# A change to a kernel

A Trainium2 kernel in raw Bass. Each change is traced through the code before it is run; then its result is given, and at the end why.

## The inputs

From the reference program:

~~~python
kernel_name = 'mk_decoder_postln_d1_seqx_r2_c735e5'
~~~

The reference program's inputs, by name, type and shape:

~~~text
x: float32 [16, 224, 512]
ctx_1024: float32 [16, 750, 512]
L0_attn_Wq: float32 [32, 32]
L0_attn_Wk: float32 [32, 32]
L0_attn_Wv: float32 [32, 32]
L0_attn_Wu: float32 [512, 512]
L0_attn_bu: float32 [512]
L0_xattn_Wq: float32 [512, 512]
L0_xattn_bq: float32 [512]
L0_xattn_Wk: float32 [512, 512]
L0_xattn_bk: float32 [512]
L0_xattn_Wv: float32 [512, 512]
L0_xattn_bv: float32 [512]
L0_ffn_wf: float32 [512, 512]
L0_ffn_uf: float32 [512, 512]
L0_ffn_bf: float32 [512]
L0_ffn_wi: float32 [512, 512]
L0_ffn_ui: float32 [512, 512]
L0_ffn_bi: float32 [512]
L0_ffn_wc: float32 [512, 512]
L0_ffn_uc: float32 [512, 512]
L0_ffn_bc: float32 [512]
L0_ffn_wo: float32 [512, 512]
L0_ffn_uo: float32 [512, 512]
L0_ffn_bo: float32 [512]
L0_ffn_in_c: float32 [512]
~~~

## The kernel

This version passes the check below. Parts that the changes do not touch are left out, as marked.

~~~python
from contextlib import ExitStack
import numpy as np
import concourse.bass as bass
from concourse import mybir
F32 = mybir.dt.float32
F32R = mybir.dt.float32r
BF16 = mybir.dt.bfloat16
ALU = mybir.AluOpType
ACT = mybir.ActivationFunctionType
AX = mybir.AxisListType
B, T, D = 16, 224, 512
H, C = 16, 32
TC = 2
R = T // TC
KC = D // 128
TX = 750
XC, XR = 6, 125
XH = TX // 2
G = 4
NG = H // G
NEG = -1.0e30
EPS = 1e-5
def wait(eng, sem, value):
    if not (isinstance(value, int) and value <= 0):
        eng.wait_ge(sem, value)
def within(n, end):
    return not isinstance(n, int) or 0 <= n < end
def load_weight(sp, buffer, landed, dram):
    sp.dma_start(buffer[:], dram.rearrange("(k p) e -> p k e", p=128)).then_inc(landed, 16)
def self_attention(nc, io, x1, raw, raw_in):
    with ExitStack() as ctx:
        def sb(name, shape, dt=F32):
            return ctx.enter_context(nc.sbuf_tensor("a_" + name, shape, dt))
        def sem(name):
            return ctx.enter_context(nc.semaphore("a_" + name))
        identity = sb("identity", [128, 128])
        identity_b = sb("identity_b", [R, R], BF16)
        mask = sb("mask", [R, 2, R], BF16)
        wq4 = sb("wq4", [C, G, C])
        wk4 = sb("wk4", [C, G, C])
# ... lines 41 to 44 left out
        w_lo = sb("w_lo", [128, KC, D], F32R)
        bu_raw = sb("bu_raw", [128, D])
        bu_split = sb("bu_split", [128, D], F32R)
        two_rows = sb("two_rows", [128, R])
# ... lines 49 to 60 stand in the diff
        yt_lo = sb("yt_lo", [128, 2, NG, T], F32R)
        r = sb("r", [R, TC, D])
        stats = sb("stats", [R, TC, 6])
        mv = sb("mv", [R, TC, 2])
# ... lines 65 to 68 left out
        ps_s = ctx.enter_context(nc.psum_tensor("a_ps_s", [128, G, 512], F32))
        ps_t = ctx.enter_context(nc.psum_tensor("a_ps_t", [128, 2, 512], F32))
        ps_w = ctx.enter_context(nc.psum_tensor("a_ps_w", [128, 512], F32))
# ... lines 72 to 77 left out
        prep_id = sem("prep_id")
        prep_mm = sem("prep_mm")
        prep_act = sem("prep_act")
# ... lines 81 to 86 stand in the diff
        max_done = sem("max_done")
        exp_done = sem("exp_done")
# ... lines 89 to 95 stand in the diff
        wu_done = sem("wu_done")
        r_done = sem("r_done")
        stats_done = sem("stats_done")
        mv_done = sem("mv_done")
        veps_done = sem("veps_done")
        rstd_done = sem("rstd_done")
        xn_done = sem("xn_done")
# ... lines 103 to 110 stand in the diff
        @block.sync
        def _(sp):
            def columns(b, odd):
                if not within(b, B):
                    return
                wait(sp, s_done, 2 * NG * (b - 1))
                sp.dma_start(xt[:, odd, :, :], io["xt"][b].rearrange("(g p) t -> p g t", p=128)).then_inc(xt_in[odd], 16)
# ... lines 118 to 125 stand in the diff
                sp.wait_ge(xn_done, TC * (b + 1))
# ... lines 127 to 134 stand in the diff
            columns(0, 0)
            load_weight(sp, wu_raw, wu_in, io["wu_t"])
            sp.wait_ge(const_ready, 1)
            for g in range(G):
                sp.dma_start(wv_diag[C * g:C * g + C, C * g:C * g + C], io["wv"]).then_inc(diag_in, 16)
# ... lines 140 to 153 stand in the diff
        def _(pe):
            pe.wait_ge(const_ready, 8)
            pe.wait_ge(w_in, 2 * G * 16)
            pe.matmul(ps_z[:, 0:128], wq4[:, :, :], wk4[:, :, :], start=True, stop=True).then_inc(prep_mm, 1)
            def z(m, odd, j, landed):
                if not within(m, PAIRS):
                    return
                wait(pe, xt_in[odd], 16 * landed)
# ... lines 162 to 164 left out
            def s(n, m, odd, g, half):
                if not within(n, STEPS):
# ... lines 167 to 171 left out
                for h in heads:
                    rows = slice(C * h, C * h + C)
                    pe.matmul(ps_s[0:R, h, 0:T], zs[rows, g, R:T], xt[rows, odd, g, :], start=True, stop=False, skip_group_check=True)
                for h in heads:
                    rows = slice(C * h, C * h + C)
                    pe.matmul(ps_s[0:R, h, T:T + R], zs[rows, g, 0:R], xt[rows, odd, g, 0:R], start=False, stop=False,
                              skip_group_check=True)
# ... lines 179 to 198 stand in the diff
                for h in range(G):
                    pe.matmul(ps_z[C * h:C * h + C, 0:T], xrow[:, odd, 0, 128 * g + C * h:128 * g + C * h + C], pt0[:, g % 2, h, :],
                              start=True, stop=False, skip_group_check=True)
                for h in range(G):
# ... lines 203 to 223 stand in the diff
            pe.wait_ge(diag_in, 4 * 16)
            for k in range(KC):
                if k >= 2:
                    pe.wait_ge(prep_dve, k - 1)
                pe.matmul(ps_s[:, k % 2, :], wv_diag[:], wu_raw[:, k, :], start=True, stop=True).then_inc(prep_mm, 1)
            pe.wait_ge(prep_dve, KC + 1)
            def steps(i, odd):
# ... lines 231 to 258 stand in the diff
            act.wait_ge(const_ready, 8)
            for g in range(G):
                own = slice(C * g, C * g + C)
                a = act.activation(a_diag[own, own], ps_z[own, C * g:C * g + C], ACT.Copy, scale=float(D) ** -0.5)
            a.then_inc(prep_act, 1)
# ... lines 264 to 275 stand in the diff
                if not within(n, STEPS):
                    return
                if g == 0:
# ... lines 279 to 284 stand in the diff
                wait(act, z_done, m + 1)
                wait(act, s_done, 4 * (m - 1))
                act.activation(zs[:, 2 * j:2 * j + 2, :], ps_z[:, 0:2 * T], ACT.Copy).then_inc(zc_done, 1)
            z_copy(0, 0)
            for k in range(KC):
                act.wait_ge(prep_mm, 2 + k)
                act.activation(w_hi[:, k, :], ps_s[:, k % 2, :], ACT.Copy).then_inc(prep_act, 1)
            act.activation(two_rows_r[:], two_rows[:], ACT.Copy).then_inc(prep_act, 1)
            act.wait_ge(bu_in, 32)
            act.activation(bu_split[:], bu_raw[:], ACT.Copy).then_inc(prep_act, 1)
            def steps(b, odd):
                for g in range(NG):
                    n = NG * b + g
# ... lines 298 to 308 stand in the diff
                for odd in range(2):
                    steps(2 * i + odd, odd)
            for b in range(B - 2, B + 1):
                steps(b, b % 2)
        @block.vector
        def _(dve):
            def smax(n, g, half):
                if not within(n, STEPS):
# ... lines 317 to 319 left out
                dve.tensor_reduce(nmax[:, g % 2, 1, heads], ps_s[0:R, heads, 0:T], AX.X, ALU.max, negate=True)
                dve.tensor_reduce(nmax[:, g % 2, 0, heads], ps_s[0:R, heads, T:T + R], AX.X, ALU.max, negate=True).then_inc(max_done, 1)
            def inverse(n, g):
                if not within(n, STEPS):
                    return
                wait(dve, exp_done, 2 * (n + 1))
                wait(dve, norm_done, 2 * (n - 1))
                dve.reciprocal(rinv[:, g % 2, :, :], rsum[:, g % 2, :, :]).then_inc(rinv_done, 1)
            def pt_copy(n, g, unit):
                if not within(n, STEPS):
# ... lines 330 to 347 stand in the diff
                for c in range(TC):
                    wait(dve, r_done, TC * b + c + 1)
                    dve.bn_stats(stats[:, c, :], r[:, c, :]).then_inc(stats_done, 1)
                for c in range(TC):
                    dve.wait_ge(prep_act, 1)
                    wait(dve, stats_done, TC * b + c + 1)
                    dve.bn_aggr(mv[:, c, :], stats[:, c, :]).then_inc(mv_done, 1)
                wait(dve, mv_done, TC * (b + 1))
                dve.tensor_scalar(veps[:, :, 0], mv[:, :, 1], EPS, None, ALU.add).then_inc(veps_done, 1)
            def norm(b):
                if not within(b, B):
                    return
                wait(dve, rstd_done, b + 1)
                wait(dve, stored, 16 * b)
                for c in range(TC):
                    dve.tensor_scalar(xn[:, c, :], r[:, c, :], mv[:, c, 0:1], rstd[:, c, :], ALU.subtract, ALU.mult)\
                       .then_inc(xn_done, 1)
            for k in range(KC):
                dve.wait_ge(prep_act, 2 + k)
                dve.tensor_tensor(w_lo[:, k, :], ps_s[:, k % 2, :], w_hi[:, k, :], ALU.subtract).then_inc(prep_dve, 1)
# ... lines 368 to 400 stand in the diff
            pool.memset(wv_diag[:], 0.0).then_inc(const_ready, 1)
            pool.memset(bu_raw[:], 0.0).then_inc(const_ready, 1)
            pool.memset(a_diag[:], 0.0).then_inc(const_ready, 1)
            pool.memset(two_rows[:], 0.0).then_inc(const_ready, 1)
            pool.memset(identity[:], 1.0).then_inc(const_ready, 1)
# ... lines 406 to 408 left out
            pool.affine_select(out=identity[:], in_=identity[:], compare_op=ALU.is_equal, fill=0.0, base=0,
                               pattern=[[-1, 128]], channel_multiplier=1).then_inc(prep_id, 1)
            pool.affine_select(out=mask[:], in_=mask[:], compare_op=ALU.is_ge, fill=NEG, base=0,
# ... lines 412 to 417 left out
            pool.tensor_copy(identity_b[:], identity[0:R, 0:R]).then_inc(const_ready, 1)
            pool.wait_ge(const_ready, 8)
            def normalise(n, g):
                if not within(n, STEPS):
                    return
                wait(pool, rinv_done, n + 1)
                for c, p, w in ((1, p1, T), (0, p0, R)):
                    inv = rinv[:, g % 2, c, :].rearrange("p (h a) -> p h a", a=1).to_broadcast((R, G, w))
                    pool.tensor_tensor(p[:, g % 2, :, :], p[:, g % 2, :, :], inv, ALU.mult).then_inc(norm_done, 1)
            def power(b):
                if not within(b, B):
                    return
                wait(pool, veps_done, b + 1)
                wait(pool, xn_done, TC * b)
                pool.tensor_tensor(rstd[:], veps[:], mhalf[:], ALU.pow).then_inc(rstd_done, 1)
                wait(pool, rstd_done, b + 1)
            def steps(b):
# ... lines 435 to 441 stand in the diff
            with pool.Fori(3, B - 1) as b:
# ... lines 443 to 449 stand in the diff
            return ctx.enter_context(nc.sbuf_tensor("x_" + name, shape, dt))
        def sem(name):
            return ctx.enter_context(nc.semaphore("x_" + name))
        identity = sb("identity", [128, 128])
# ... lines 454 to 498 left out
        ps_s = ctx.enter_context(nc.psum_tensor("x_ps_s", [128, 4, 512], F32))
        ps_g = ctx.enter_context(nc.psum_tensor("x_ps_g", [128, 2, 512], F32))
        ps_h = ctx.enter_context(nc.psum_tensor("x_ps_h", [128, 2, 512], F32))
# ... lines 502 to 531 left out
        pt_done = sem("pt_done")
# ... lines 533 to 538 left out
        r_done = sem("r_done")
# ... lines 540 to 549 left out
        def _(sp):
            def loads(b):
# ... lines 552 to 556 left out
                sp.dma_start(ct_raw[:], io["ct"][b].rearrange("(k p) t -> p k t", p=128)).then_inc(ct_in, 16)
                if within(b - 3, B):
                    store(b - 3)
                wait(sp, cxl_done, XC * b)
                sp.dma_start(cx_raw[:], io["cx"][b].rearrange("(c p) d -> p c d", p=XR)).then_inc(cx_in, 16)
            def store(b):
                sp.wait_ge(xn_done, TC * (b + 1))
                sp.dma_start(x2[b].rearrange("(c p) d -> p c d", p=R), xn[:]).then_inc(stored, 16)
            sp.dma_start(bv_all[:], io["xbv"].rearrange("(a d) -> a d", a=1).to_broadcast((R, D))).then_inc(bias_in, 16)
            with nc.allow_non_contiguous_dma(reason="biases by partition"):
                sp.dma_start(bq[:], io["xbq"].rearrange("(k p a) -> p k a", p=128, a=1)).then_inc(bias_in, 16)
                sp.dma_start(bk[:], io["xbk"].rearrange("(k p a) -> p k a", p=128, a=1)).then_inc(bias_in, 16)
# ... lines 569 to 571 left out
            for i, name in enumerate(("wf_t", "wi_t", "wc_t")):
                load_weight(sp, raw[i], raw_in[i], io[name])
            with sp.Fori(3, B) as b:
                loads(b)
            for b in range(B - 3, B):
                store(b)
            sp.wait_ge(stored, 16 * B)
        @block.tensor
        def _(pe):
            pe.wait_ge(raw_in[0], 16)
            pe.wait_ge(raw_in[1], 16)
            for dk in range(KC):
                for k in range(KC):
                    mm = pe.matmul(ps_s[:, dk, :], wq[:, k, 128 * dk:128 * dk + 128], wk[:, k, :], start=(k == 0), stop=(k == KC - 1))
                mm.then_inc(prep_mm, 1)
# ... lines 587 to 593 left out
            for k in range(KC):
                mm = pe.matmul(ps_h[0:R, 0, 0:1], bk_all[:, k, :], bq[:, k, :], start=(k == 0), stop=(k == KC - 1))
            mm.then_inc(prep_mm, 1)
# ... lines 597 to 599 left out
            def x1_turn(b):
                wait(pe, x1_in, 16 * (b + 1))
                wait(pe, otl_done, b - 1)
                for k in range(KC):
                    for c in range(TC):
                        mm = pe.transpose(ps_g[:, k // 2, (k % 2) * T + c * R:(k % 2) * T + c * R + R],
                                          x1_raw[:, c, 128 * k:128 * k + 128], identity[0:R, 0:R])
                mm.then_inc(x1t_done, 1)
            def p_turn(b):
                wait(pe, exp_done, TC * (b + 1))
                for j in range(XC):
                    for c in range(TC):
                        mm = pe.transpose(ps_s[0:XR, j // 2, (j % 2) * T + c * R:(j % 2) * T + c * R + R],
                                          p[:, c, XR * j:XR * j + XR], identity[0:R, 0:R])
                mm.then_inc(pt_done, 1)
            def zt(b):
                wait(pe, x1tl_done, b + 1)
                wait(pe, r_done, TC * (b - 1))
                for ck in range(KC):
                    i = 0
                    for m, x in ((m_hi, x1t_hi), (m_lo, x1t_hi), (m_hi, x1t_lo)):
                        for k in range(KC):
                            mm = pe.matmul(pair(ps_h, ck), m[:, k, 128 * ck:128 * ck + 128], x[:, k, :],
                                           start=(i == 0), stop=(i == 3 * KC - 1))
                            i += 1
                mm.then_inc(zt_done, 1)
            def ot(b):
# ... lines 627 to 629 left out
                for dk in range(KC):
                    i = 0
                    for v, q in ((cx_hi, pt_hi), (cx_lo, pt_hi), (cx_hi, pt_lo)):
                        for j in range(XC):
                            mm = pe.matmul(pair(ps_g, dk), v[:, j, 128 * dk:128 * dk + 128], q[:, j, :],
                                           start=(i == 0), stop=(i == 3 * XC - 1))
                            i += 1
                mm.then_inc(ot_done, 1)
            def s(b):
# ... lines 639 to 641 left out
                for c in range(TC):
                    i = 0
                    for z, x in ((zt_hi, ct_hi), (zt_hi, ct_lo), (zt_lo, ct_hi)):
                        for k in range(KC):
                            for half in range(2):
                                mm = pe.matmul(ps_s[0:R, 2 * c + half, 0:XH + 1], z[:, k, c * R:c * R + R],
                                               x[:, k, half * XH:half * XH + XH + 1], start=(i == 0), stop=(i == 3 * KC - 1))
                            i += 1
                    mm.then_inc(s_done, 1)
            def out(b):
                wait(pe, otl_done, b + 1)
                wait(pe, ztl_done, min(b + 2, B) if isinstance(b, int) else b + 2)
                for c in range(TC):
                    i = 0
                    for y, w in ((ot_hi, wv_hi), (ot_hi, wv_lo), (ot_lo, wv_hi)):
                        for k in range(KC):
                            mm = pe.matmul(ps_h[0:R, c, :], y[:, k, c * R:c * R + R], w[:, k, :],
                                           start=(i == 0), stop=(i == 3 * KC - 1))
                            i += 1
                    mm.then_inc(out_done, 1)
            def step(b):
                if within(b - 1, B):
                    p_turn(b - 1)
                if within(b, B):
                    zt(b)
                if within(b - 1, B):
                    ot(b - 1)
                if within(b, B):
                    s(b)
                if within(b + 1, B):
                    x1_turn(b + 1)
                if within(b - 1, B):
                    out(b - 1)
            x1_turn(0)
            for b in range(2):
                step(b)
            with pe.Fori(2, B - 1) as b:
                step(b)
            step(B - 1)
            step(B)
        @block.scalar
        def _(act):
            act.wait_ge(raw_in[2], 16)
            for dk in range(KC):
                act.activation(wv_hi[:, dk, :], wv[:, dk, :], ACT.Copy).then_inc(prep_hi, 1)
                act.wait_ge(prep_mm, dk + 1)
                act.activation(m_hi[:, dk, :], ps_s[:, dk, :], ACT.Copy).then_inc(prep_hi, 1)
            def x1th(b):
                wait(act, x1t_done, b + 1)
                wait(act, zt_done, b)
                act.activation(x1t_hi[:, 0:2, :], ps_g[:, 0, 0:2 * T], ACT.Copy)
                act.activation(x1t_hi[:, 2:4, :], ps_g[:, 1, 0:2 * T], ACT.Copy).then_inc(x1th_done, 1)
            def cth(b):
                wait(act, ct_in, 16 * (b + 1))
                wait(act, s_done, TC * b)
                for k in range(KC):
                    act.activation(ct_hi[:, k, 0:TX], ct_raw[:, k, :], ACT.Copy).then_inc(cth_done, 1)
            def pth(b):
                wait(act, pt_done, b + 1)
                wait(act, ot_done, b)
                for j in range(XC // 2):
                    a = act.activation(pt_hi[:, 2 * j:2 * j + 2, :], ps_s[0:XR, j, 0:2 * T], ACT.Copy)
                a.then_inc(pth_done, 1)
            def zth(b):
                wait(act, zt_done, b + 1)
                wait(act, s_done, TC * b)
                for k in range(KC):
                    a = act.activation(zt_hi[:, k, :], pair(ps_h, k), ACT.Identity, bias=zbias[:, k:k + 1])
                a.then_inc(zth_done, 1)
            def oth(b):
                wait(act, ot_done, b + 1)
                wait(act, out_done, TC * b)
                act.activation(ot_hi[:, 0:2, :], ps_g[:, 0, 0:2 * T], ACT.Copy)
                act.activation(ot_hi[:, 2:4, :], ps_g[:, 1, 0:2 * T], ACT.Copy).then_inc(oth_done, 1)
            def cxh(b):
                wait(act, cx_in, 16 * (b + 1))
                wait(act, ot_done, b)
                for j in range(XC):
                    act.activation(cx_hi[:, j, :], cx_raw[:, j, :], ACT.Copy).then_inc(cxh_done, 1)
            def exp(b):
                wait(act, pt_done, b)
                wait(act, rinv_done, b)
                for c in range(TC):
                    wait(act, shift_done, TC * b + c + 1)
                    act.activation(p[:, c, :].rearrange("p (a t) -> p a t", a=2), ps_s[0:R, 2 * c:2 * c + 2, 0:XH],
                                   ACT.Exp, bias=shift[:, c:c + 1], accum_out=rsum[:, c:c + 1]).then_inc(exp_done, 1)
            def step(b):
                if within(b - 1, B):
                    pth(b - 1)
                if within(b, B):
                    if not (isinstance(b, int) and b == 0):
                        cth(b)
                    zth(b)
                if within(b - 1, B):
                    oth(b - 1)
                if within(b, B):
                    cxh(b)
                    exp(b)
                if within(b + 1, B):
                    x1th(b + 1)
            cth(0)
            x1th(0)
            for b in range(2):
                step(b)
            with act.Fori(2, B - 1) as b:
                step(b)
            step(B - 1)
            step(B)
        @block.vector
        def _(dve):
            dve.wait_ge(made, 3)
            dve.wait_ge(bias_in, 48)
            for k in range(KC):
                dve.tensor_scalar(bk_all[:, k, :], ones[:], bk[:, k, :], None, ALU.mult).then_inc(spread, 1)
# ... lines 756 to 769 left out
            def row_bias(b):
                for c in range(TC):
                    wait(dve, dot_done, TC * b + c)
                    dve.tensor_tensor_reduce(out=dot[:], in0=x1_raw[:, c, :], in1=kbias[:], scale=1.0, scalar=0.0,
                                             op0=ALU.mult, op1=ALU.add, accum_out=rowdot[:, c:c + 1]).then_inc(dot_done, 1)
                wait(dve, dot_done, TC * (b + 1))
                wait(dve, shift_done, TC * b)
                dve.tensor_scalar(rowbias[:], rowdot[:], qk_bias[:, 0:1], None, ALU.add).then_inc(rowbias_done, 1)
# ... lines 778 to 783 left out
            def ztl(b):
                wait(dve, zth_done, b + 1)
                for k in range(KC):
                    q = dve.scalar_tensor_tensor(out=zt_lo[:, k, :], in0=pair(ps_h, k), scalar=zbias[:, k:k + 1],
                                                 in1=zt_hi[:, k, :], op0=ALU.add, op1=ALU.subtract)
# ... lines 789 to 793 left out
            def row_max(b):
                wait(dve, rowbias_done, b + 1)
                for c in range(TC):
# ... lines 797 to 799 left out
                    dve.tensor_tensor(biased_max[:, c:c + 1], smax[:, c:c + 1], rowbias[:, c:c + 1], ALU.add).then_inc(biased_done, 1)
# ... lines 801 to 804 left out
            def residual(b, odd):
                wait(dve, x1b_done, b + 1)
                for c in range(TC):
                    wait(dve, out_done, TC * b + c + 1)
                    dve.scalar_tensor_tensor(out=r[:, c, :], in0=ps_h[0:R, c, :], scalar=rinv[:, c:c + 1], in1=x1b[:, odd, c, :],
                                             op0=ALU.mult, op1=ALU.add).then_inc(r_done, 1)
            def statistics(b):
                for c in range(TC):
                    wait(dve, r_done, TC * b + c + 1)
                    dve.bn_stats(stats[:, c, :], r[:, c, :]).then_inc(stats_done, 1)
                for c in range(TC):
                    dve.wait_ge(pad_done, 1)
                    wait(dve, stats_done, TC * b + c + 1)
                    dve.bn_aggr(mv[:, c, :], stats[:, c, :]).then_inc(mv_done, 1)
                wait(dve, mv_done, TC * (b + 1))
                dve.tensor_scalar(veps[:, :, 0], mv[:, :, 1], EPS, None, ALU.add).then_inc(veps_done, 1)
            def inverse(b):
                wait(dve, exp_done, TC * (b + 1))
                wait(dve, r_done, TC * b)
                dve.reciprocal(rinv[:], rsum[:]).then_inc(rinv_done, 1)
            def norm(b):
                wait(dve, rstd_done, b + 1)
                wait(dve, stored, 16 * b)
                for c in range(TC):
                    dve.tensor_scalar(xn[:, c, :], r[:, c, :], mv[:, c, 0:1], rstd[:, c, :], ALU.subtract, ALU.mult)\
                       .then_inc(xn_done, 1)
            def step(b, odd):
                if within(b - 1, B):
                    ptl(b - 1)
                if within(b, B):
                    row_bias(b)
                if within(b - 2, B):
                    statistics(b - 2)
                if within(b, B):
                    ztl(b)
                if within(b - 2, B):
                    norm(b - 2)
                if within(b - 1, B):
                    otl(b - 1)
                if within(b, B):
                    row_max(b)
                if within(b + 1, B):
                    x1tl(b + 1)
                if within(b - 1, B):
                    residual(b - 1, 1 - odd)
                if within(b, B):
                    inverse(b)
# ... lines 852 to 860 left out
        def _(pool):
            pool.memset(identity[:], 1.0).then_inc(made, 1)
# ... lines 863 to 870 left out
            def residual_bias(b, odd):
                wait(pool, x1_in, 16 * (b + 1))
                wait(pool, r_done, TC * (b - 1))
                pool.tensor_tensor(x1b[:, odd, :, :], x1_raw[:], bv_all[:, :].rearrange("p (a d) -> p a d", a=1).to_broadcast((R, TC, D)),
                                   ALU.add).then_inc(x1b_done, 1)
# ... lines 876 to 883 left out
            def power(b):
                wait(pool, veps_done, b + 1)
                wait(pool, xn_done, TC * b)
                pool.tensor_tensor(rstd[:], veps[:], mhalf[:], ALU.pow).then_inc(rstd_done, 1)
            def step(b, odd):
                if within(b, B):
                    residual_bias(b, odd)
                    ctl(b)
                if within(b - 2, B):
                    power(b - 2)
                if within(b, B):
                    cxl(b)
# ... lines 896 to 902 left out
def feed_forward(nc, io, x2, out, raw, raw_in):
    with ExitStack() as ctx:
        c_hi = ctx.enter_context(nc.sbuf_tensor("f_c_hi", [128, KC, T], F32R))
        c_lo = ctx.enter_context(nc.sbuf_tensor("f_c_lo", [128, KC, T], F32R))
        identity = ctx.enter_context(nc.sbuf_tensor("f_identity", [128, 128], F32))
        wo, uo = (tuple(ctx.enter_context(nc.sbuf_tensor(f"f_{n}_{part}", [128, KC, D], F32R)) for part in ("hi", "lo"))
# ... lines 909 to 911 left out
def recurrence(nc, io, x2, identity, c_hi, c_lo, wo, uo, raw, raw_in):
    GATES = ("f", "i", "c")
    HC = KC // 2
    with ExitStack() as ctx:
        def sb(name, shape, dt=F32):
            return ctx.enter_context(nc.sbuf_tensor("f_" + name, shape, dt))
        def sem(name):
            return ctx.enter_context(nc.semaphore("f_" + name))
# ... lines 920 to 922 left out
        bias = sb("bias", [128, 3, KC])
# ... lines 924 to 933 left out
        ps_x = ctx.enter_context(nc.psum_tensor("f_ps_x", [128, 2, 512], F32))
# ... lines 935 to 957 left out
        def _(sp):
# ... lines 959 to 962 left out
            with nc.allow_non_contiguous_dma(reason="biases by partition"):
                for j, n in enumerate(GATES):
                    sp.dma_start(bias_raw[:, j, :], io["b" + n].rearrange("(k p) -> p k", p=128)).then_inc(b_in, 16)
                sp.dma_start(c0[:], io["in_c"].rearrange("(k p) -> p k", p=128)).then_inc(b_in, 16)
# ... lines 967 to 986 left out
        def _(pe):
            pe.wait_ge(made, 3)
            def x_turn(b):
                wait(pe, x2_in, 16 * (b + 1))
                wait(pe, xtl_done, b)
                for k in range(KC):
                    for q in range(TC):
                        mm = pe.transpose(ps_x[:, k // 2, (k % 2) * T + q * R:(k % 2) * T + q * R + R],
                                          x2_raw[:, q, 128 * k:128 * k + 128], identity[0:R, 0:R])
                mm.then_inc(xt_done, 1)
            def x_part(b):
                wait(pe, xtl_done, b + 1)
                for half in range(2):
                    for j, n in enumerate(GATES):
# ... lines 1001 to 1004 left out
                        for k2 in range(HC):
                            i = 0
                            for wp, xp in ((0, xt_hi), (1, xt_hi), (0, xt_lo)):
                                for k in range(KC):
                                    m = HC * half + k2
                                    mm = pe.matmul(region(bank, k2), w["w" + n][wp][:, k, 128 * m:128 * m + 128], xp[:, k, :],
# ... lines 1011 to 1013 left out
            def c_part(b):
                wait(pe, cl_done, 2 * (b + 1))
                for half in range(2):
                    for j, n in enumerate(GATES):
# ... lines 1018 to 1020 left out
                        for k2 in range(HC):
                            i = 0
                            for up, cp in ((0, c_hi), (1, c_hi), (0, c_lo)):
                                for k in range(KC):
                                    m = HC * half + k2
                                    mm = pe.matmul(region(bank, k2), w["u" + n][up][:, k, 128 * m:128 * m + 128], cp[:, k, :],
# ... lines 1027 to 1029 left out
            def step(b, more=True):
                x_part(b)
                if more:
                    x_turn(b + 1)
                c_part(b)
# ... lines 1035 to 1040 left out
        def _(act):
# ... lines 1042 to 1060 left out
            def step(b, more=True):
                if more:
                    xth(b + 1)
                gates(b)
# ... lines 1065 to 1074 left out
        def _(dve):
# ... lines 1076 to 1111 left out
            def step(b, more=True):
                if more:
                    xtl(b + 1)
                state(b)
# ... lines 1116 to 1126 left out
def output_gate(nc, io, x2, out, identity, c_hi, c_lo, wo, uo):
    SLOTS = 4
    with ExitStack() as ctx:
        def sb(name, shape, dt=F32):
            return ctx.enter_context(nc.sbuf_tensor("o_" + name, shape, dt))
        def sem(name):
            return ctx.enter_context(nc.semaphore("o_" + name))
        bo_all = sb("bo_all", [R, D])
        mhalf = sb("mhalf", [R, TC, 1])
        base = sb("base", [R, TC, D])
# ... lines 1137 to 1147 left out
        ps_x = ctx.enter_context(nc.psum_tensor("o_ps_x", [128, 2, 2, 512], F32))
        ps_o = ctx.enter_context(nc.psum_tensor("o_ps_o", [128, 2, 2, 512], F32))
# ... lines 1150 to 1160 left out
        r_done = sem("r_done")
# ... lines 1162 to 1169 left out
        def _(sp):
# ... lines 1171 to 1174 left out
            def store(n, s):
                sp.wait_ge(y_done, n + 1)
                sp.dma_start(out[n].rearrange("(c p) d -> p c d", p=R), y[:, s, :, :]).then_inc(stored[s], 16)
# ... lines 1178 to 1188 left out
        def _(pe):
            for q in range(TC):
                i = 0
                for cp, up in ((c_hi, 0), (c_hi, 1), (c_lo, 0)):
                    for k in range(KC):
                        mm = pe.matmul(ps_o[0:R, 0, q, :], cp[:, k, q * R:q * R + R], uo[up][:, k, :],
# ... lines 1195 to 1197 left out
            def turn(i, u):
# ... lines 1199 to 1203 left out
                for k in range(KC):
                    for q in range(TC):
                        mm = pe.transpose(ps_x[:, s, k // 2, (k % 2) * T + q * R:(k % 2) * T + q * R + R],
                                          x2_raw[:, u % SLOTS, q, 128 * k:128 * k + 128], identity[0:R, 0:R])
                mm.then_inc(xt_done, 1)
            def product(i, u):
# ... lines 1210 to 1214 left out
                for q in range(TC):
                    j = 0
                    for xp, wp in ((xt_hi, 0), (xt_hi, 1), (xt_lo, 0)):
                        for k in range(KC):
                            mm = pe.matmul(ps_o[0:R, s, q, :], xp[:, s, k, q * R:q * R + R], wo[wp][:, k, :],
# ... lines 1220 to 1223 left out
            def steps(i):
                for u in range(SLOTS):
                    turn(i, u + 1)
                    product(i, u)
# ... lines 1228 to 1232 left out
        def _(act):
# ... lines 1234 to 1248 left out
            def steps(i):
                for u in range(SLOTS):
                    xth(SLOTS * i + u + 1, u + 1)
                    tanh(SLOTS * i + u, u)
# ... lines 1253 to 1257 left out
        def _(dve):
# ... lines 1259 to 1278 left out
            def statistics(n, u):
                if not within(n, B):
                    return
                s = u % 2
                wait(dve, r_done, n + 1)
                for q in range(TC):
                    v = dve.bn_stats(stats[:, s, q, :], r[:, s, q, :])
                v.then_inc(stats_done, 1)
                dve.wait_ge(base_done, 1)
                wait(dve, stats_done, n + 1)
                for q in range(TC):
                    v = dve.bn_aggr(mv[:, s, q, :], stats[:, s, q, :])
                v.then_inc(mv_done, 1)
                wait(dve, mv_done, n + 1)
                dve.tensor_scalar(veps[:, s, :, 0], mv[:, s, :, 1], EPS, None, ALU.add).then_inc(veps_done, 1)
            def norm(n, u):
                if not within(n, B):
                    return
                s = u % 2
                wait(dve, rstd_done, n + 1)
                wait(dve, stored[s], 8 * (n - s))
                for q in range(TC):
                    v = dve.tensor_scalar(y[:, s, q, :], r[:, s, q, :], mv[:, s, q, 0:1], rstd[:, s, q, :], ALU.subtract, ALU.mult)
                v.then_inc(y_done, 1)
            xtl(0, 0)
            def steps(i):
                for u in range(SLOTS):
                    n = SLOTS * i + u
                    xtl(n + 1, u + 1)
                    statistics(n - 1, u + 1)
                    with_base(n, u)
                    norm(n - 1, u + 1)
# ... lines 1311 to 1317 left out
        def _(pool):
            pool.memset(mhalf[:], -0.5).then_inc(made, 1)
            pool.wait_ge(made, 1)
            def residual(n, u):
                wait(pool, h_done, n + 1)
                wait(pool, y_done, n - 1)
                pool.tensor_tensor(r[:, u % 2, :, :], h[:, u % 2, :, :], x2_raw[:, u, :, :], ALU.add).then_inc(r_done, 1)
            def power(n, u):
                wait(pool, veps_done, n + 1)
                wait(pool, y_done, n - 1)
                pool.tensor_tensor(rstd[:, u % 2, :, :], veps[:, u % 2, :, :], mhalf[:], ALU.pow).then_inc(rstd_done, 1)
            def steps(i):
                for u in range(SLOTS):
                    residual(SLOTS * i + u, u)
                    power(SLOTS * i + u, u)
# ... lines 1333 to 1344 left out
def kernel(**inputs):
# ... lines 1346 to 1371 left out
    arrays, io = {}, {}
    for name, array in laid_out.items():
        arrays["in_" + name] = np.ascontiguousarray(array)
        io[name] = nc.dram_tensor("in_" + name, array.shape, F32, kind="ExternalInput").ap()
# ... lines 1376 to 1379 left out
~~~

## The check

Each version is built for the chip and then run in the instruction-level simulator with its race detector on. The run must end, and the outputs must be finite and agree with the reference within bounds. A version can fail by a data race, a semaphore race, a deadlock, NaN or inf, wrong values, a read of memory that it has not written, or a refusal by the build. The simulator fills memory that was never written with NaN and refuses most reads of bytes that still belong to an earlier tile.

## Change 1, to the kernel above

~~~diff
--- before.py
+++ after.py
@@ -49,12 +49,13 @@
         two_rows_r = sb("two_rows_r", [128, R], F32R)
         xt = sb("xt", [128, 2, NG, T])
         xrow = sb("xrow", [R, 2, TC, D])
+        xres = sb("xres", [R, 2, TC, D])
         zs = sb("zs", [128, NG, T])
         nmax = sb("nmax", [R, 2, TC, G])
         rsum = sb("rsum", [R, 2, TC, G])
         rinv = sb("rinv", [R, 2, TC, G])
-        p0 = sb("p0", [R, 2, G, R])
-        p1 = sb("p1", [R, 2, G, T])
+        p0 = sb("p0", [R, NG, G, R])
+        p1 = sb("p1", [R, NG, G, T])
         pt0 = sb("pt0", [R, 2, G, T])
         pt1 = sb("pt1", [R, 2, G, R])
         yt_hi = sb("yt_hi", [128, 2, NG, T], F32R)
@@ -81,6 +82,7 @@
         prep_dve = sem("prep_dve")
         xt_in = [sem(f"xt_in{i}") for i in range(2)]
         xrow_in = [sem(f"xrow_in{i}") for i in range(2)]
+        xres_in = [sem(f"xres_in{i}") for i in range(2)]
         z_done = sem("z_done")
         zc_done = sem("zc_done")
         s_done = sem("s_done")
@@ -89,7 +91,8 @@
         rinv_done = sem("rinv_done")
         norm_done = sem("norm_done")
         t_done = sem("t_done")
-        pt_done = sem("pt_done")
+        ptd_done = sem("ptd_done")
+        pta_done = sem("pta_done")
         pv_done = sem("pv_done")
         yh_done = sem("yh_done")
         yl_done = sem("yl_done")
@@ -103,8 +106,8 @@
         stored = sem("stored")
         STEPS = B * NG
         PAIRS = STEPS // 2
-        def unit_bank(unit):
-            return ps_t[0:R, int(unit > 0), 0:G * R].rearrange("p (h t) -> p h t", h=G)
+        def unit_bank(g, unit):
+            return ps_t[0:R, (g + unit) % 2, 0:G * R].rearrange("p (h t) -> p h t", h=G)
         def transposed(g, unit):
             return (pt0[:, g % 2, :, R:T], pt1[:, g % 2, :, :], pt0[:, g % 2, :, 0:R])[unit]
         block = ctx.enter_context(nc.Block())
@@ -118,8 +121,13 @@
             def rows(b, odd):
                 if not within(b, B):
                     return
+                wait(sp, pv_done, NG * (b - 1))
+                sp.dma_start(xrow[:, odd, :, :], io["x"][b].rearrange("(c p) d -> p c d", p=R)).then_inc(xrow_in[odd], 16)
+            def residual_rows(b, odd):
+                if not within(b, B):
+                    return
                 wait(sp, r_done, TC * (b - 1))
-                sp.dma_start(xrow[:, odd, :, :], io["x"][b].rearrange("(c p) d -> p c d", p=R)).then_inc(xrow_in[odd], 16)
+                sp.dma_start(xres[:, odd, :, :], io["x"][b].rearrange("(c p) d -> p c d", p=R)).then_inc(xres_in[odd], 16)
             def store(b):
                 if not within(b, B):
                     return
@@ -127,8 +135,9 @@
                 sp.dma_start(x1[b].rearrange("(c p) d -> p c d", p=R), xn[:]).then_inc(stored, 16)
             def step(b, odd):
                 columns(b + 1, 1 - odd)
-                rows(b, odd)
-                store(b - 2)
+                residual_rows(b - 1, 1 - odd)
+                store(b - 3)
+                rows(b + 1, 1 - odd)
             for j in range(G):
                 sp.dma_start(wq4[:, j, :], io["wq"]).then_inc(w_in, 16)
                 sp.dma_start(wk4[:, j, :], io["wk"]).then_inc(w_in, 16)
@@ -140,14 +149,15 @@
             sp.wait_ge(const_ready, 2)
             for row in (0, 32):
                 sp.dma_start(bu_raw[row:row + 1, :], io["bu"].rearrange("(a d) -> a d", a=1)).then_inc(bu_in, 16)
-            for b in range(2):
-                step(b, b)
+            rows(0, 0)
+            for b in range(4):
+                step(b, b % 2)
             for i, name in enumerate(("xwq", "xwk", "xwv_t")):
                 load_weight(sp, raw[i], raw_in[i], io[name])
-            with sp.Fori(1, B // 2 - 1) as i:
+            with sp.Fori(2, B // 2 - 1) as i:
                 for odd in range(2):
                     step(2 * i + odd, odd)
-            for b in range(B - 2, B + 2):
+            for b in range(B - 2, B + 3):
                 step(b, b % 2)
             sp.wait_ge(stored, 16 * B)
         @block.tensor
@@ -179,20 +189,23 @@
                 for h in heads:
                     mm = pe.matmul(ps_s[0:R, h, R:T + R], identity_b[:], mask[:, :, :], start=False, stop=True, skip_group_check=True)
                 mm.then_inc(s_done, 1)
-            def t(n, g, units):
+            def t(n, g, unit):
                 if not within(n, STEPS):
                     return
-                for unit in units:
-                    wait(pe, norm_done, 2 * n + (2 if unit == 2 else 1))
-                    wait(pe, pt_done, (3 * n - 2, 3 * n, 3 * n + 2)[unit])
-                    for h in range(G):
-                        src = (p1[:, g % 2, h, 0:R], p1[:, g % 2, h, R:T], p0[:, g % 2, h, :])[unit]
-                        mm = pe.transpose(ps_t[0:R, int(unit > 0), h * R:h * R + R], src, identity[0:R, 0:R])
-                    mm.then_inc(t_done, 1)
+                wait(pe, norm_done, 2 * n + (2 if unit == 2 else 1))
+                if unit == 1:
+                    wait(pe, pta_done, n)
+                else:
+                    wait(pe, ptd_done, 2 * n + (1 if unit == 2 else 0))
+                for h in range(G):
+                    src = (p1[:, g, h, 0:R], p1[:, g, h, R:T], p0[:, g, h, :])[unit]
+                    mm = pe.transpose(ps_t[0:R, (g + unit) % 2, h * R:h * R + R], src, identity[0:R, 0:R])
+                mm.then_inc(t_done, 1)
             def pv(n, g, odd, landed, m):
                 if not within(n, STEPS):
                     return
-                wait(pe, pt_done, 3 * (n + 1))
+                wait(pe, ptd_done, 2 * (n + 1))
+                wait(pe, pta_done, n + 1)
                 wait(pe, xrow_in[odd], 16 * landed)
                 wait(pe, zc_done, min(m, PAIRS) if isinstance(m, int) else m)
                 wait(pe, yl_done, n)
@@ -203,21 +216,19 @@
                     mm = pe.matmul(ps_z[C * h:C * h + C, R:T], xrow[:, odd, 1, 128 * g + C * h:128 * g + C * h + C], pt1[:, g % 2, h, :],
                                    start=False, stop=True, skip_group_check=True)
                 mm.then_inc(pv_done, 1)
-            def wu(b, odd, c, part):
+            def wu(b, odd, c, first, last):
                 if not within(b, B):
                     return
-                if part == 0:
+                if first == 0:
                     wait(pe, yl_done, NG * (b + 1))
                     wait(pe, r_done, TC * b + c)
                 products = [(two_rows_r[:], bu_split[:])]
                 for y, w in ((yt_hi, w_hi), (yt_hi, w_lo), (yt_lo, w_hi)):
                     products += [(y[:, odd, k, c * R:c * R + R], w[:, k, :]) for k in range(KC)]
-                first, last = PARTS[part]
                 for i in range(first, last):
                     mm = pe.matmul(ps_w[0:R, :], *products[i], start=(i == 0), stop=(i == len(products) - 1))
                 if last == len(products):
                     mm.then_inc(wu_done, 1)
-            PARTS = ((0, 3), (3, 8), (8, 1 + 3 * KC))
             pe.wait_ge(prep_act, 1)
             z(0, 0, 0, 1)
             pe.wait_ge(wu_in, 16)
@@ -231,28 +242,35 @@
                 b = 2 * i + odd
                 for g in range(NG):
                     n = NG * b + g
-                    projection = {3: (b - 1, 1 - odd, 0), 0: (b - 2, odd, 1)}.get(g, (-1, 0, 0))
+                    projection = {3: (b - 1, 1 - odd, 0), 0: (b - 2, odd, 0), 1: (b - 2, odd, 1), 2: (b - 2, odd, 1)}[g]
+                    base = 7 if g % 2 == 0 else 0
+                    def w(first, last):
+                        first, last = (min(base + i, 1 + 3 * KC) for i in (first, last))
+                        if first < last:
+                            wu(*projection, first, last)
                     s(n, 2 * b + g // 2, odd, g, 0)
-                    wu(*projection, 0)
+                    w(0, 2)
+                    t(n - 2, (g - 2) % NG, 0)
+                    w(2, 3)
+                    pv(n - 3, (g - 3) % NG, *((odd, i + 1) if g == 3 else (1 - odd, i + odd)), 2 * b + (1, 2, 2, 3)[g])
+                    w(3, 4)
+                    t(n - 2, (g - 2) % NG, 1)
+                    w(4, 5)
                     s(n, 2 * b + g // 2, odd, g, 1)
-                    pv(n - 3, (g - 3) % NG, *((odd, i + 1) if g == 3 else (1 - odd, i + odd)), 2 * b + (1, 2, 2, 3)[g])
-                    t(n - 2, (g - 2) % NG, (2,))
-                    wu(*projection, 1)
+                    w(5, 6)
+                    t(n - 2, (g - 2) % NG, 2)
+                    w(6, 7)
                     if g == 0:
                         z(2 * b + 1, odd, 1, i + 1)
                     if g == 2:
                         z(2 * b + 2, 1 - odd, 0, i + odd + 1)
-                    wu(*projection, 2)
-                    t(n - 1, (g - 1) % NG, (0, 1))
             for b in range(4):
                 steps(b // 2, b % 2)
             with pe.Fori(2, B // 2 - 1) as i:
                 for odd in range(2):
                     steps(i, odd)
-            for b in range(B - 2, B + 1):
+            for b in range(B - 2, B + 2):
                 steps(b // 2, b % 2)
-            for part in range(3):
-                wu(B - 1, (B - 1) % 2, 1, part)
         @block.scalar
         def _(act):
             act.wait_ge(prep_mm, 1)
@@ -264,12 +282,12 @@
             def exp(n, g, half):
                 if not within(n, STEPS):
                     return
-                wait(act, t_done, 3 * (n - 1))
+                wait(act, t_done, 3 * (n - 3))
                 wait(act, max_done, 2 * n + half + 1)
                 for h in (2 * half, 2 * half + 1):
                     for c in (1, 0):
                         src = ps_s[0:R, h, 0:T] if c else ps_s[0:R, h, T:T + R]
-                        e = act.activation((p1 if c else p0)[:, g % 2, h, :], src, ACT.Exp, bias=nmax[:, g % 2, c, h:h + 1],
+                        e = act.activation((p1 if c else p0)[:, g, h, :], src, ACT.Exp, bias=nmax[:, g % 2, c, h:h + 1],
                                            accum_out=rsum[:, g % 2, c, h:h + 1])
                 e.then_inc(exp_done, 1)
             def yh(n, g, b, odd):
@@ -279,6 +297,12 @@
                     wait(act, wu_done, TC * (b - 1))
                 wait(act, pv_done, n + 1)
                 act.activation(yt_hi[:, odd, g, :], ps_z[:, 0:T], ACT.Copy).then_inc(yh_done, 1)
+            def pt_copy(n, g):
+                if not within(n, STEPS):
+                    return
+                wait(act, pv_done, n - 1)
+                wait(act, t_done, 3 * n + 3)
+                act.activation(transposed(g, 2), unit_bank(g, 2), ACT.Copy).then_inc(pta_done, 1)
             def z_copy(m, j):
                 if not within(m, PAIRS):
                     return
@@ -298,11 +322,12 @@
                     y_odd = odd if g == 3 else 1 - odd
                     exp(n, g, 0)
                     yh(n - 3, (g - 3) % NG, b, y_odd)
-                    exp(n, g, 1)
+                    pt_copy(n - 2, (g - 2) % NG)
                     if g == 0:
                         z_copy(2 * b + 1, 1)
                     if g == 2:
                         z_copy(2 * b + 2, 0)
+                    exp(n, g, 1)
             for b in range(4):
                 steps(b, b % 2)
             with act.Fori(2, B // 2 - 1) as i:
@@ -330,18 +355,19 @@
                     return
                 wait(dve, pv_done, n - 1)
                 wait(dve, t_done, 3 * n + unit + 1)
-                dve.tensor_copy(transposed(g, unit), unit_bank(unit)).then_inc(pt_done, 1)
+                dve.tensor_copy(transposed(g, unit), unit_bank(g, unit)).then_inc(ptd_done, 1)
             def yl(n, g, odd):
                 if not within(n, STEPS):
                     return
                 wait(dve, yh_done, n + 1)
                 dve.tensor_tensor(yt_lo[:, odd, g, :], ps_z[:, 0:T], yt_hi[:, odd, g, :], ALU.subtract).then_inc(yl_done, 1)
-            def residual(b, odd, c):
+            def residual(b, odd, c, landed):
                 if not within(b, B):
                     return
                 wait(dve, wu_done, TC * b + c + 1)
                 wait(dve, xn_done, TC * b)
-                dve.tensor_tensor(r[:, c, :], ps_w[0:R, :], xrow[:, odd, c, :], ALU.add).then_inc(r_done, 1)
+                wait(dve, xres_in[odd], 16 * landed)
+                dve.tensor_tensor(r[:, c, :], ps_w[0:R, :], xres[:, odd, c, :], ALU.add).then_inc(r_done, 1)
             def statistics(b):
                 if not within(b, B):
                     return
@@ -368,33 +394,30 @@
             dve.wait_ge(prep_act, 3 + KC)
             low = slice(32, 33)
             dve.tensor_tensor(bu_split[low, :], bu_raw[low, :], bu_split[low, :], ALU.subtract).then_inc(prep_dve, 1)
-            def steps(b, odd):
+            def steps(i, odd):
+                b = 2 * i + odd
                 for g in range(NG):
                     n = NG * b + g
                     y_odd = odd if g == 3 else 1 - odd
-                    if g < TC:
-                        residual(b - 2, odd, g)
+                    if g % 2 == 1:
+                        residual(b - 2, odd, g // 2, i)
+                    if g == 3:
+                        statistics(b - 2)
                     smax(n, g, 0)
+                    pt_copy(n - 2, (g - 2) % NG, 0)
                     inverse(n - 1, (g - 1) % NG)
-                    for unit in range(2):
-                        pt_copy(n - 2, (g - 2) % NG, unit)
+                    if g == 0:
+                        norm(b - 3)
+                    pt_copy(n - 2, (g - 2) % NG, 1)
+                    yl(n - 3, (g - 3) % NG, y_odd)
                     smax(n, g, 1)
-                    yl(n - 3, (g - 3) % NG, y_odd)
-                    pt_copy(n - 2, (g - 2) % NG, 2)
-                    if g == 1:
-                        statistics(b - 2)
-                    if g == 2:
-                        norm(b - 2)
             for b in range(4):
-                steps(b, b % 2)
+                steps(b // 2, b % 2)
             with dve.Fori(2, B // 2 - 1) as i:
                 for odd in range(2):
-                    steps(2 * i + odd, odd)
-            for b in range(B - 2, B + 1):
-                steps(b, b % 2)
-            residual(B - 1, 1, 0)
-            residual(B - 1, 1, 1)
-            statistics(B - 1)
+                    steps(i, odd)
+            for b in range(B - 2, B + 2):
+                steps(b // 2, b % 2)
             norm(B - 1)
         @block.gpsimd
         def _(pool):
@@ -435,7 +458,7 @@
                 for g in range(NG):
                     n = NG * b + g
                     normalise(n - 1, (g - 1) % NG)
-                    if g == 2:
+                    if g == 3:
                         power(b - 2)
             for b in range(3):
                 steps(b)
@@ -443,7 +466,7 @@
                 steps(b)
             steps(B - 1)
             steps(B)
-            power(B - 1)
+            steps(B + 1)
 def cross_attention(nc, io, x1, x2, raw, raw_in):
     with ExitStack() as ctx:
         def sb(name, shape, dt=F32):
~~~

### Trace

1. Hunks in order.
- SBUF: `xres` is added. `p0` and `p1` grow from 2 slots to NG = 4. `xres_in` is added. `pt_done` splits into `ptd_done` and `pta_done`.
- `unit_bank` now gives bank `(g + unit) % 2` of `ps_t`.
- SP: `rows` waits on `pv_done`; `residual_rows` is new; `step` is reordered.
- PE: `t` handles one unit and reads `p1[:, g, ...]` and `p0[:, g, ...]`. `pv` waits on both copy counters. `wu` takes an index range, and the step order changes.
- ACT: `exp` waits `3 * (n - 3)` and writes slot `g`. A new `pt_copy` handles unit 2.
- DVE: `residual` reads `xres`, the steps are reordered, and the tail is folded into `steps`.
- Pool: `power` moves to g == 3 and `steps(B + 1)` is added. The hunk begins below `normalise`.

2. Space. `xres` adds 2·2·512·4 = 8192 B, `p0` adds 3584 and `p1` adds 7168, or 18944 B per partition. The visible large buffers plus three 8192 B weight buffers come to about 150 KiB, against about 208 KiB usable. PSUM sizes do not change.

3. Are the `ps_t` banks reused safely? Number the turns k = 3n + unit. The banks alternate, so each turn's predecessor in its bank is k-2.
- t(n,0) follows (n-1,1), the DVE's copy number 2n. The wait is `ptd_done` >= 2n.
- t(n,1) follows (n-1,2), ACT's copy number n. The wait is `pta_done` >= n.
- t(n,2) follows (n,0), the DVE's copy 2n+1. The wait is 2n+1.
All three match. PE fills one bank while the other is read, which satisfies the bank rule in the Trainium skill's PSUM page.

4. `pt0` and `pt1`, slot g%2: both copies wait `pv_done` n-1, so pv(n-2) is finished. `pv` waits `ptd_done` 2(n+1) and `pta_done` n+1, so all three pieces are present. The new ACT copy reads PSUM and writes SBUF in fp32, which is legal.

5. `xrow`: loading batch b+1 waits `pv_done` 4b, so batch b-1 in the same slot has been consumed. The `landed` value in `pv` is i+1 at g == 3. Otherwise it is i + odd for batch b-1: b = 4 gives batch 3, i = 2, odd = 0, and the second load of slot 1. This is correct.

6. `xres`: `residual_rows(b-1)` waits r_done 2(b-2), so batch b-3 has been read. `residual(b-2, odd, g//2, i)` waits 16·i; for b = 2, i = 1, which is the first load. For b = 17, i = 8, batch 15 is the eighth load of slot 1. This closes.

7. Projection: g = 3 runs products 0..6 and g = 0 runs 7..12 for c = 0. g = 1 and g = 2 do the same for c = 1. There are 1 + 12 = 13 products, all covered. The tail through b = 17 reaches batch 15, c = 1 at g = 1 and 2, and the DVE residual at g = 3 follows. The last `norm(B - 1)` stays outside.

8. Do the SP waits form a cycle? At step b, `store(b - 3)` needs `norm(b - 3)` at DVE step b, g = 0. That needs `power(b - 3)` at pool step b-1, g = 3. `rows(b + 1)` needs pv(4b-1) at PE step 4b+2, and its data is first used at 4b+7. No cycle appears.

9. `p0` and `p1` slots: `exp(n)` writes `(p1 if c else p0)[:, g, h, :]` and `t` reads slot g. The writer between them is `normalise`, which no hunk touches:
`pool.tensor_tensor(p[:, g % 2, :, :], p[:, g % 2, :, :], inv, ALU.mult).then_inc(norm_done, 1)`.
- n = 0: exp, normalise and t all use slot 0.
- n = 1: all use slot 1.
- n = 2: exp writes slot 2, normalise rewrites slot 0, t reads slot 2.
- n = 3: exp writes slot 3, normalise rewrites slot 1, t reads slot 3.
Half of the head groups therefore reach `pv` without their 1/sum factor. That is a certain value error, since exp(x - max) rows do not sum to one in general. The values stay finite.

10. Is the misplaced write also unordered with something? Take normalise(2) on slot 0.
- Against t(0) reading slot 0: normalise(2) waits `rinv_done` 3, from inverse(2). On the DVE that follows `pt_copy(1, .., 0)`? In step 3 the order is smax(3,0), pt_copy(1,0), inverse(2), and pt_copy(1,0) waits t_done 4. So t(0) is finished and this pair is ordered.
- Against exp(4, half 0), which writes slot 0, heads 0 and 1: its waits are `t_done` 3(4-3) = 3 and `max_done` 9. t_done 3 covers t(0) only. max_done 9 comes from smax(4,0), fed by s(4,0).

11. Does s(4,0) or smax(4,0) inherit norm_done 5 or 6? On PE, s(4,0) comes before t(2,0), the first instruction to wait norm_done 5. The last earlier one is t(1,2), with norm_done 4, which is normalise(1). On the DVE, smax(4,0) comes before pt_copy(2,0), and the latest earlier inverse is inverse(2), with norm_done 2. ACT's last copy before exp(4,0) is pt_copy(1), with t_done 6. None of these covers normalise(2). Part of the wait lines in `s` and `smax` is left out, but their printed roles concern `ps_s`, `nmax` and `zs`. Nothing printed orders the pool write and the ACT write. Half 1 is ordered, because smax(4,1) follows pt_copy(2,0) and pt_copy(2,1), at least for `p1`.

12. Before the change, exp(n) waited t_done 3(n-1), which covered normalise(n-2). The relaxed count is sound for slot g, but not for a pool write that lands in slot g%2. The same pair recurs as normalise(3) against exp(5) on slot 1, and in every batch.

13. `rsum`: exp(n) overwrites the sums that inverse(n-2) read. smax(n,0) comes after inverse(n-2) on the DVE and max_done carries it. `nmax`: smax(n) follows inverse(n-2), which waited exp_done 2(n-1). Both close.

14. Weighing. The root fault is the unchanged `g % 2` in `normalise`. It gives certain wrong values at the final comparison. It also leaves normalise(2) and exp(4,0) as unordered writes to slot 0 of `p1` and `p0`, which the race detector should meet in batch 1, long before outputs are compared. A data race is the forecast, with wrong values as the alternative if an unprinted wait orders that pair.

Verdict before the run: it fails with a data race (chance of passing: 2 in 100).

### Result

The version failed with a data race.

~~~text
RaceCondition: Single-core race (core 0)
WRITE(a_p1) without proper synchronization with prior op WRITE(a_p1) which is Pool instruction #22, but this WRITE is only synchronized with Pool instructions through #21.
Prior Instruction I-3810 :  PL TensorTensor wait:S[a_rinv_done]>=3 out=[dt.float32@a_p1_set:[[3584, 112], [1, 896]]] in=[dt.float32@a_p1_set:[[3584, 112], [1, 896]], dt.float32@a_rinv_set+4:[[16, 112], [1, 4], [0, 224]]] op=AluOpType.mult  update:S[a_norm_done]++1
Current Instruction I-2192 : ACT Activation wait:S[a_max_done]>=9 out=[dt.float32@a_p1_set:[[3584, 112], [1, 224]], dt.float32@a_rsum_set+4:[[16, 112], [1, 1]]] in=[dt.float32@a_ps_s_set:[[2048, 112], [1, 224]], dt.float32@a_nmax_set+4:[[16, 112], [1, 1]], 1, 0] func=ActivationFunctionType.Exp 
~~~

## Trying a fix

Steps 9 to 11 already found this fault. Pool I-3810, which waits `a_rinv_done` >= 3, is `normalise(2)` on `p1`; ACT I-2192, which waits `a_max_done` >= 9, is `exp(4)`, half 0. The repair must give `normalise` slot `g` of both `p` buffers, while `rinv` keeps two slots.

~~~diff
--- before.py
+++ after.py
@@ -447,5 +447,5 @@
                 for c, p, w in ((1, p1, T), (0, p0, R)):
                     inv = rinv[:, g % 2, c, :].rearrange("p (h a) -> p h a", a=1).to_broadcast((R, G, w))
-                    pool.tensor_tensor(p[:, g % 2, :, :], p[:, g % 2, :, :], inv, ALU.mult).then_inc(norm_done, 1)
+                    pool.tensor_tensor(p[:, g, :, :], p[:, g, :, :], inv, ALU.mult).then_inc(norm_done, 1)
             def power(b):
                 if not within(b, B):
~~~

`exp`, `normalise` and `t` now name the same slot. The next writer of a slot is `exp(n)` after step n-4, and its `t_done` 3(n-3) covers t(n-4), whose last unit waited for both products of `normalise(n-4)`. No count or space total changes. The remaining risk is a second fault in the reordered steps, such as a left-out wait in `s`, `z` or `smax`; the printed waits of the copies, loads and tail close. Chance of passing: 90 in 100.

The patched version passed the check.

The run confirms that `exp`, `normalise` and `t` on one slot pass the whole check, so no left-out wait of the reordered steps fails there. It was not run on a chip. The patch cures the fault: it changes two slot indices, adds no wait and gives up none of the change. Restoring the tighter wait in `exp` would not be another place to mend, since groups 2 and 3 would stay unscaled.

## Why change 1 failed

The rule is the message's: two engines' writes to the same bytes need an order between them. In the passing kernel exp(n) waited `t_done` 3(n-1), which covered t(n-2) and hence normalise(n-2), and all users shared `g % 2`. By the code a chip is harmed too: at g = 2 and 3 `t` reads rows that were never scaled, whatever the timing (not run).

The trace in hindsight. Steps 9 to 11 decided it: the stale `g % 2`, then the exact pair. Step 12 is false in "in every batch": the pair normalise(4b+2) and exp(4b+4) exists for b = 0 to 14 only, since exp(64) is outside STEPS = 64; the same bound holds for slot 1. The result settles step 11's doubt about the left-out lines of `s` and `smax`: they do not order this pair. Step 2's total of about 150 KiB is too high: the large buffers it means, with left-out shapes such as those of `w_hi`, `wu_raw` and `xn` inferred from their uses, come to about 135 KiB with the three weight buffers. Its conclusion that the space suffices holds, and the kernel built. The unscaled groups in step 9 come from the same index, and the patched version scales them; their effect on values was not run, since the race stopped the failing version first.

To carry over. When a buffer gains slots and a writer's wait is loosened to match, check the slot index in every user of that buffer, above all an in-place update that the diff leaves untouched.
